# A change to a kernel

A Trainium2 kernel in raw Bass. Each change is traced through the code before it is run; then its result is given, and at the end why.

## The inputs

The reference program's inputs, by name, type and shape:

~~~text
x: float32 [4, 256, 128]
ctx_1024: float32 [4, 256, 128]
L0_attn_qkv_w: float32 [384, 128]
L0_attn_temperature: float32 [16, 1, 1]
L0_attn_proj_w: float32 [128, 128]
L0_attn_proj_b: float32 [128]
L0_xattn_Wq: float32 [128, 128]
L0_xattn_bq: float32 [128]
L0_xattn_Wk: float32 [128, 128]
L0_xattn_bk: float32 [128]
L0_xattn_Wv: float32 [128, 128]
L0_xattn_bv: float32 [128]
L0_xattn_Er: float32 [256, 8]
L0_ffn_router_w: float32 [128, 8]
L0_ffn_router_b: float32 [8]
L0_ffn_w1: float32 [8, 128, 1024]
L0_ffn_b1: float32 [8, 1024]
L0_ffn_w2: float32 [8, 512, 128]
L0_ffn_b2: float32 [8, 128]
~~~

## The kernel

This version passes the check below. Parts that the changes do not touch are left out, as marked.

~~~python
from contextlib import ExitStack
import concourse.bass as bass
from concourse import mybir
FP32 = mybir.dt.float32
BF16 = mybir.dt.bfloat16
I32 = mybir.dt.int32
U32 = mybir.dt.uint32
ALU = mybir.AluOpType
ACT = mybir.ActivationFunctionType
AX = mybir.AxisListType
NB, NT, C = 4, 256, 128
H, D = 16, 8
P = 128
TT = NT // P
# ... lines 15 to 17 left out
VW = 32
NTERM = 6
SR = NTERM * D
# ... lines 21 to 25 left out
NTILE = NB * TT + E - 1
LN_EPS = 1e-5
MASKED = -1e30
ROW = C + 1
REGION = NB * NT
NMORE = NTILE - E
PARKED = NMORE + 1
OUTS = 4
BLANK_PIECES, BLANK_ROWS = 4, 9
WARMING = {"nm1": 15, "x2T": 2, "lg": 6, "rk": 4}
AT_ONCE = 2
AT_START = (5, 1, 14)
# ... lines 38 to 69 stand in the diff
    B.tr3.3 B.sc4.3 W.v3.0 W.v4.0 B.x2T.2 B.sh3.3 B.tr4.3 B.sc5.3 B.sh4.3 B.lg.2 B.tr5.3 W.v5.0 B.sc6.3 B.sh5.3
    B.tr6.3 B.sc7.3 B.pv0.3 B.sh6.3 B.tr7.3 B.rk.2 B.sh7.3 B.nm0.3 B.pv1.3 B.nm1.3 B.ln2.3 B.x2T.3 B.lg.3 B.rk.3
""")
A_FILLS = {"A1.qkv": ("qkv0", "qkv1"), "A1.qkT": ("qkT",), "A2.pv1": ("pv0",), "A2.nm0": ("norm0",), "A2.k2T": ("k2T",),
           "A2.pv3": ("pv1",), "A2.nm1": ("norm1",), "A2.oT": ("oT",), "A2.proj": ("proj",), "A2.x1T": ("x1T",),
           "A2.q2T": ("q2T",), "A1.shT0": ("shiftT0",), "A1.shT1": ("shiftT1",)}
B_FILLS = {"B.v": ("v",), **{f"B.tr{q}": (f"tr{q}",) for q in range(NQB)}, "B.pv0": ("pv0",), "B.pv1": ("pv1",),
           "B.nm0": ("norm0",), "B.nm1": ("norm1",), "B.x2T": ("x2T",), "B.lg": ("logits",), "B.rk": ("ranks",)}
def fills(table):
    return [(b, f) for stage, step, b in ORDER for f in table.get(f"{stage}.{step}", ())]
IN_A = {use: n + 1 for n, use in enumerate(fills(A_FILLS))}
IN_B = {use: n + 1 for n, use in enumerate(fills(B_FILLS))}
SCORES = [(name, b, int(step[len(name):])) for stage, step, b in ORDER for name in (step.rstrip("0123456789"),)
          if (stage, name) in (("A1", "d"), ("A2", "st"))]
# ... lines 84 to 86 left out
def pace_points():
    points, last = {}, None
    for stage, step, b in ORDER:
        name, index = step.rstrip("0123456789"), step[len(step.rstrip("0123456789")):]
        if stage == "W":
            points[step] = last
        elif (stage, step) in PACED_BY or (stage, name) in PACED_BY:
# ... lines 94 to 106 left out
def a_full(b, use):
    return IN_A[b, use]
def b_full(b, use):
    return IN_B[b, use]
def build(nc, x_rows, x_cols, ctx_cols, wqkv_t, temperature, wproj_t, proj_b, wq_t, bq, wk_t, bk, wv_t, bv,
          er_t, router_w, router_b, w1, b1_cols, w2, b2, out):
    ctx = ExitStack()
    with ctx:
# ... lines 115 to 132 left out
        before = sb("before", [P, P], BF16)
# ... lines 134 to 138 left out
        wqkv = sb("wqkv", [P, 3 * C])
# ... lines 140 to 155 left out
        xT = sb("xT", [P, NT])
        x_tok = sb("x_tok", [P, TT, C])
        xpb = sb("xpb", [P, TT, C])
        qkv = sb("qkv", [P, TT, 3 * C])
        sq = sb("sq", [P, 4, C], BF16)
        n2 = sb("n2", [P, 4])
        n2c = sb("n2c", [P, 4])
        rn = sb("rn", [P, 4])
        qkT = sb("qkT", [P, 2, NT])
        restA = sb("restA", [P, 2, NT])
        qkn = restA[:, :, :].rearrange("p w t -> p (w t)").rearrange("p (t w d h) -> p t w d h", t=TT, w=2, d=D)
        SpA = sb("SpA", [P, 3, 2, NT], BF16)
        V1 = sb("V1", [P, TT, H, VW])
        QS0 = sb("QS0", [P, H, NT], BF16)
        KS0 = sb("KS0", [P, H // 2, NT], BF16)
# ... lines 171 to 182 left out
        st1 = sb("st1", [P, TT, 6])
# ... lines 184 to 187 left out
        x1T = sb("x1T", [P, NT])
# ... lines 189 to 192 left out
        V2 = sb("V2", [P, TT, H, VW])
# ... lines 194 to 214 left out
        st2 = sb("st2", [P, TT, 6])
# ... lines 216 to 219 left out
        x2T = sb("x2T", [P, NT])
# ... lines 221 to 256 left out
        blank = w1_sb[:, 3:5, :].rearrange("p e t -> p (e t)")[:, 0:BLANK_ROWS * ROW].rearrange("p (r c) -> p r c", c=ROW)
        flatP1 = P1[:, :, :, :, :].rearrange("p g k h q -> p (g k h q)")
        flatP2b = P2b[:, :, :, :].rearrange("p k h q -> p (k h q)")
        PICKS = 3 * H * SR
        picks = flatP2b[:, 0:PICKS].bitcast(BF16)
        pick_q, pick_k = (picks[:, i * PICKS:(i + 1) * PICKS].rearrange("p (w j m) -> p w j m", w=3, m=2 * SR) for i in range(2))
# ... lines 263 to 266 left out
        K_BLOCKS = ((0, 2, 5, 1), (1, 0, 6, 5), (2, 1, 2, 1))
        def picked_blocks(table, part, g, first, past, step):
            blocks = table[:, part, :, g * SR:(g + 1) * SR].rearrange("p j (k d) -> p j k d", d=D)[:, :, first:past:step, :]
            of_heads = identb[:, :].rearrange("p (d g j) -> p g j d", g=2, d=D)[:, g, :, :]
            return blocks, of_heads.unsqueeze(2).broadcast_to(blocks.shape)
        odd_rows = sb("odd_rows", [P, 1])
# ... lines 273 to 281 left out
        xg, = rooms(KZr, ((NTILE, ROW),))
        act_, xgT, y, res3, early_rows, slot_no, at_slot, xb2 = rooms(flatP1, ((2, F), (2, P), (OUTS, C), (2, C), (AT_ONCE, ROW), (AT_ONCE, P), (AT_ONCE * TT, P), (2, C)))
# ... lines 284 to 289 left out
        st3 = sb("st3", [P, 2, 6])
        mv3 = sb("mv3", [P, 2, 2])
        ve3 = sb("ve3", [P, 2])
        rs3 = sb("rs3", [P, 2])
        token = sb("token", [P, NTILE], I32)
        SA = pb("SA", [P, 2, 512])
        MA = pb("MA", [P, 512])
        SB = pb("SB", [P, 4, 512])
# ... lines 298 to 309 stand in the diff
            "oh_ok", "slot_ok", "row_known", "te_ok", "scat", "bias_in", "more_cols_ok", "more_in0", "more_in1", "more_in2", "more_in3", "more_in4", "more_in5", "more_in6", "xb2_ok",
            "early_in", "slot_no_ok", "at_slot_ok", "xg_in0", "xg_in1", "xg_in2", "xg_in3", "xgT_full", "xgT_ok", "gate_full", "up_full", "sg_ok", "act_ok", "down_full", "res3_ok", "st3_ok", "mv3_ok",
            "ve3_ok", "rs3_ok", "x3_ok", "o_out0", "o_out1", "o_out2", "o_out3",
        )}
        block = ctx.enter_context(nc.Block())
        def scattered(b):
            return 16 * BLANK_PIECES + 16 * TT * b
        def wait(eng, name, value):
            if not (value <= 0):
                eng.wait_ge(s[name], value)
        def turns(steps):
            for stage, step, b in ORDER:
                name, index = step.rstrip("0123456789"), step[len(step.rstrip("0123456789")):]
# ... lines 323 to 331 left out
            return next(g_ for g_ in XG_GROUPS if g_[1] <= j < g_[2])
        def wait_rows(eng, j):
            name, first, past = group_of(j)
            wait(eng, name, 16 * (past - first))
        @block.sync
        def _(sp):
# ... lines 338 to 344 stand in the diff
            load(rb_row[:, :], router_b.partition_broadcast(P), "c_in")
            load(bq_col[:, :], bq.unsqueeze(1), "c_in")
            load(bk_col[:, :], bk.unsqueeze(1), "c_in")
            load(wproj[:, :], wproj_t, "w_in")
            load(wq[:, :], wq_t, "w_in")
            load(wk[:, :], wk_t, "w_in")
            load(wv[:, :], wv_t, "w_in")
            load(wr[:, :], router_w, "w_in")
            load(er[:, :], er_t, "er_in")
            load(bias_cols[:, :, :], b1_cols, "bias_in")
            Q_ROWS = (((0, 3, 0),), ((5, 1, 1),), ((3, 2, 1),))
            K_ROWS = (((2, 3, 0),), ((5, 1, 1),), ((0, 2, 1),))
            def write_parts(dst, Sp, which, rows, name):
                for at, n, first in rows:
                    src = Sp[:, 0, which, :].unsqueeze(1).broadcast_to([P, n, NT]) if n == 3 else Sp[:, first:first + n, which, :]
                    load(dst[which, at:at + n].rearrange("w p t -> p w t"), src, name)
            def stack(parts, which):
                return parts[which].rearrange("w (d h) t -> (w d) h t", h=H)
            def half_stack(parts, which, g):
                return parts[which].rearrange("w (d g j) t -> g (w d) j t", g=2, j=H // 2)[g]
            def next_x(b):
                if b + 1 < NB:
                    sp.wait_ge(s["ma_full"], a_full(b, "qkv1"))
# ... lines 368 to 372 left out
            def q_k_out(b):
                if b == 0:
                    return
                wait(sp, "qs_in", (b - 1) * 64)
                for part in range(3):
                    sp.wait_ge(s["spa_ok"], 3 * b + part + 1)
# ... lines 379 to 382 left out
            def q_k_in(b):
# ... lines 384 to 386 left out
                sp.wait_ge(s["pa_out"], b * 96)
# ... lines 388 to 392 left out
            def shift_rows(b, a):
                sp.wait_ge(s["ma_free"], a_full(b, f"shiftT{a}"))
# ... lines 395 to 400 left out
            def residual_in(b):
                wait(sp, "xpb_ok", b)
# ... lines 403 to 407 left out
            def cross_keys(b):
                wait(sp, "kz_in", b * 32)
                for part in range(3):
                    sp.wait_ge(s["spk_ok"], 3 * b + part + 1)
# ... lines 412 to 420 left out
            def cross_queries(b):
                wait(sp, "qz_in", b * 32)
                wait(sp, "qh_in", b * 32)
                for part in range(3):
                    sp.wait_ge(s["spq_ok"], 3 * b + part + 1)
# ... lines 426 to 443 left out
            sp.wait_ge(s["sc_full"], NQB * (NB - 1))
            load(b2_row[:, :, :].rearrange("p e c -> p (e c)"), b2.rearrange("e c -> (e c)").partition_broadcast(P), "bias_in")
            sp.wait_ge(s["ma_full"], a_full(NB - 1, "pv1"))
            sp.wait_ge(s["scat"], scattered(NB - 1))
            for e in range(AT_ONCE):
                load(early_rows[:, e, :], sorted_x[e * REGION:e * REGION + SLOTS, :], "early_in")
            sp.wait_ge(s["scat"], scattered(NB))
            for e in range(E):
                load(xg[:, e, :], sorted_x[e * REGION:e * REGION + SLOTS, :], group_of(e)[0])
            sp.wait_ge(s["st_full"], 16 * NB)
            sp.wait_ge(s["sc_full"], NQB * NB)
# ... lines 455 to 459 left out
            def more_weights(d):
                e = sp.value_load(tile_e[0:1, d:d + 1], min_val=0, max_val=E - 1)
                load(more_w1[d], one(w1[bass.ds(e, 1)]), f"more_in{d}")
                load(more_w2[d], one(w2[bass.ds(e, 1)]), f"more_in{d}")
                load(more_b2[:, d, :], one(b2[bass.ds(e, 1), :]).partition_broadcast(P), f"more_in{d}")
# ... lines 465 to 473 left out
        def _(pool):
            n = [0]
            def link(ins):
                ins.then_inc(s["pchain"], 1)
                n[0] += 1
                pool.wait_ge(s["pchain"], n[0])
            g = nc.gpsimd
            link(g.memset(half[:, :], -0.5))
            link(g.memset(ident[:, :], 0.0))
            g.affine_select(out=ident[:, :], in_=ident[:, :], compare_op=ALU.not_equal, fill=1.0,
# ... lines 484 to 502 stand in the diff
                    wait(pool, *pace_point(step))
            def blank_store(b, k):
                paced(f"bl{k}")
                pool.dma_start(store[k], blank.rearrange("p r c -> p (r c)").unsqueeze(1).broadcast_to(store[k].shape)).then_inc(s["scat"], 16)
            def picks_of_both(b, k):
                paced(f"pk{k}")
                link(g.memset(wide_picks.bitcast(U32), 0))
                of_heads = identb[:, :].rearrange("p (d h) -> p h d", h=H)
                for part, first, past, step in ((0, 0, 3, 1), (1, 3, 6, 2), (2, 4, 5, 1)):
                    for at in (0, 64):
                        blocks = pick_both[:, part, :, at:at + SR].rearrange("p h (k d) -> p h k d", d=D)[:, :, first:past:step, :]
                        link(g.tensor_copy(blocks, of_heads.unsqueeze(2).broadcast_to(blocks.shape)))
                pool.sem_inc(s["both_ok"], 1)
# ... lines 516 to 522 left out
            def down_weights(b, e):
                paced(f"v{e}")
                if e < 6:
                    pool.wait_ge(s["st_full"], 16 * NB)
                pool.dma_start(w2_sb[:, e, :, :], w2[e]).then_inc(s["bigw"], 16)
            def late_constants(b):
# ... lines 529 to 531 left out
                link(g.affine_select(out=before[:, :], in_=before[:, :], compare_op=ALU.is_gt, fill=0.0,
                                     base=0, pattern=[[1, P]], channel_multiplier=-1))
                link(g.iota(x2[:, :, C], pattern=[[P, TT]], base=-NT, channel_multiplier=1, allow_small_or_imprecise_dtypes=True))
                link(g.iota(expert_row[:, :], pattern=[[REGION, E]], base=0, channel_multiplier=0, allow_small_or_imprecise_dtypes=True))
                link(g.iota(iota_e[:, :], pattern=[[1, E]], base=-E, channel_multiplier=0, allow_small_or_imprecise_dtypes=True))
                link(g.iota(iota_t[:, :], pattern=[[1, NMORE]], base=0, channel_multiplier=0, allow_small_or_imprecise_dtypes=True))
                g.iota(iota_c[:, :], pattern=[[SLOTS, NTK - 1]], base=SLOTS, channel_multiplier=0, allow_small_or_imprecise_dtypes=True).then_inc(s["consts"], 1)
            def words(tile):
                return tile[:, :, :].rearrange("p h t -> p (h t)").bitcast(U32)
            def second_stacks():
                link(g.memset(words(QS1), 0))
                link(g.memset(words(KS1), 0))
                g.memset(words(KS1[96:97, :, :]), 0x3F803F80).then_inc(s["stack_fill"], 1)
                pool.wait_ge(s["stack_fill"], 1)
            def cross_key_rows():
                link(g.memset(words(KZ), 0))
                link(g.memset(words(QH0), 0))
                g.memset(words(KS2), 0).then_inc(s["kz_fill"], 1)
                pool.wait_ge(s["kz_fill"], 1)
            def constants(b, k):
                if k == 5:
# ... lines 553 to 559 stand in the diff
                        for blk, w in enumerate((1, 2, 0, 0, 0, 1)):
                            pool.dma_start(ErS[half_ + D * blk:half_ + D * blk + D, at:at + NT], er_parts[:, w, :]).then_inc(s["er_stacked"], 16)
                        pool.dma_start(ErS[half_ + SR:half_ + SR + 1, NT + at:NT + at + 140], er_mask[:, NT:NT + 140]).then_inc(s["er_stacked"], 16)
# ... lines 563 to 568 stand in the diff
                if b > 0:
                    wait(pool, "ma_free", a_full(b - 1, "proj"))
                g.tensor_tensor(out=xpb[:, :, :], in0=x_tok[:, :, :],
                                in1=pbias[:, :].unsqueeze(1).broadcast_to([P, TT, C]), op=ALU.add).then_inc(s["xpb_ok"], 1)
            def root2(b, _):
                if b == NB - 1:
                    pool.wait_ge(s["ma_full"], a_full(b, "pv1"))
                    g.iota(slot_no[:, :, :], pattern=[[REGION, AT_ONCE], [1, P]], base=0, channel_multiplier=0, allow_small_or_imprecise_dtypes=True)\
                        .then_inc(s["slot_no_ok"], 1)
                    pool.wait_ge(s["slot_no_ok"], 1)
                root(rs2[:, :], ve2[:, :], "ve2_ok", "rs2_ok", b + 1)
            def scatter_rows(b):
                if b == NB - 1:
                    pool.wait_ge(s["early_in"], 16 * AT_ONCE)
                pool.wait_ge(s["slot_ok"], b + 1)
                for i in range(TT):
                    pool.indirect_dma_start(out=sorted_x, out_offset=bass.IndirectOffsetOnAxis(ap=slot[:, i:i + 1], axis=0),
# ... lines 586 to 592 stand in the diff
                ("B", "rk"): scatter_rows, ("W", "bl"): blank_store, ("W", "u"): up_weights, ("W", "pk"): picks_of_both, ("W", "v"): down_weights,
            })
            def root3(j, par):
                pool.wait_ge(s["ve3_ok"], j + 1)
                g.tensor_tensor(out=rs3[:, par:par + 1], in0=ve3[:, par:par + 1], in1=half[:, 0:1], op=ALU.pow).then_inc(s["rs3_ok"], 1)
            def rows_home(j, par):
                pool.wait_ge(s["x3_ok"], j + 1)
                pool.indirect_dma_start(out=out.rearrange("b t c -> (b t) c"),
                                        out_offset=bass.IndirectOffsetOnAxis(ap=token[:, j:j + 1], axis=0),
                                        in_=y[:, j % OUTS, :], in_offset=None, bounds_check=NB * NT - 1, oob_is_err=False)\
# ... lines 603 to 612 left out
        def _(act):
# ... lines 614 to 616 left out
            def a_out(b, use, dst, src):
                wait(act, "ma_full", a_full(b, use))
                copy(dst, src).then_inc(s["ma_free"], 1)
            def b_out(b, use, dst, src):
                wait(act, "mb_full", b_full(b, use))
                copy(dst, src).then_inc(s["mb_free"], 1)
# ... lines 623 to 628 stand in the diff
                    for k in range(2):
                        ins = a.activation(sq[:, 2 * i + k, :], qkv[:, i, k * C:(k + 1) * C], ACT.Square,
                                           accum_out=n2[:, 2 * i + k:2 * i + k + 1])
                ins.then_inc(s["n2_ok"], 1)
            def qkT_out(b):
                wait(act, "spa_ok", 3 * b)
                a_out(b, "qkT", qkT[:, :, :], MA[:, :].rearrange("p (w t) -> p w t", w=2))
            def stacked(b, hp):
                if hp == 0:
                    act.wait_ge(s["stack0_fill"], 1)
                    act.wait_ge(s["odd_ok"], 1)
                act.wait_ge(s["ex_full"], hp + 1)
                room = SB[:, hp % 4, :]
                copy(QS0[0:SR, column_a(0, hp), :], room[0:SR, 0:NT])
                a.activation(QS0[0:2 * SR, column_a(1, hp), :], room[0:2 * SR, 0:NT], ACT.Copy, scale=odd_rows[0:2 * SR, :])
                copy(KS0[0:2 * SR, hp, :], room[0:2 * SR, NT:2 * NT]).then_inc(s["ex_out"], 1)
# ... lines 645 to 650 stand in the diff
                wait(act, f"m_out{a}", b * 16)
                a_out(b, f"shiftT{a}", nmT[:, a, :], MAb[0:TT * H // 2, 0:P])
            def exp1(b, u):
                hp, kt = divmod(u, 2)
                grp, i = divmod(hp, 2)
                act.wait_ge(s["st_full"], b * 16 + u + 1)
                if u == 8:
                    act.wait_ge(s["ma_full"], a_full(b, "pv0"))
                a.activation(P1[:, grp % 2, kt, 2 * i:2 * i + 2, :].rearrange("p h t -> p (h t)"),
                             SA[:, bank_a("st", b, u), :], ACT.Exp).then_inc(s["exp1"], 1)
            def weighed1(b, grp):
                if grp % 2:
                    a_out(b, f"pv{grp // 2}", OT1[:, :], MA[:, :])
            def first_heads(b, n):
# ... lines 665 to 668 left out
                copy(to[0:SR, :, 0:64:2], room[0:SR, :, 0:64:2])
                copy(to[64:64 + SR, :, 1:64:2], room[64:64 + SR, :, 1:64:2]).then_inc(s["first_ok"], 1)
            def rough(qb):
                return Sm if qb in (2, 3) else Sb
            def copy_scores(b, qb):
# ... lines 674 to 682 left out
                copy(rough(qb)[:, qb % 2, :], SB[:, banks_b(qb)[0], :]).then_inc(s["copied"], 1)
            def exp2(b, qb):
                act.wait_ge(s["shifted"], b * NQB + qb + 1)
                qs, at = slice(QB * (qb % 4), QB * (qb % 4) + QB), banks_b(qb)[0]
                if qb < 4:
                    a.activation(P2a[:, :, qs], SB[:, at, :].rearrange("p (h q) -> p h q", h=H), ACT.Exp)\
                        .then_inc(s["exp2"], 1)
                else:
                    a.activation(P2b[:, :, :, qs].rearrange("p k h q -> p (k h) q"),
                                 SB[:, at:at + 2, :].rearrange("p k (h q) -> p (k h) q", h=H), ACT.Exp).then_inc(s["exp2"], 1)
            def cross_query_rows(b, k):
# ... lines 694 to 699 stand in the diff
                for g in range(2):
                    blocks, of_heads = picked_blocks(pick_q, part, g, begin, past, step)
                    ins = copy(blocks, of_heads)
            ins.then_inc(s["pick_q_ok"], 1)
            turns({
                ("A1", "qkv"): qkv_out, ("A1", "qkT"): qkT_out, ("A1", "ex"): stacked, ("A1", "vcp"): values, ("A1", "shT"): shifts, ("A1", "k"): cross_query_rows,
                ("A2", "st"): exp1, ("A2", "pv"): weighed1,
                ("A2", "oT"): lambda b: a_out(b, "oT", O1T[:, :], MA[:, 0:NT]),
                ("A2", "x1T"): lambda b: a_out(b, "x1T", x1T[:, :], MA[:, 0:NT]),
                ("B", "gt"): first_heads, ("B", "sc"): copy_scores, ("B", "sh"): exp2,
                ("B", "pv"): lambda b, qt: b_out(b, f"pv{qt}", OT2[:, :], MB[:, :]),
                ("B", "x2T"): lambda b: b_out(b, "x2T", x2T[:, :], MB[:, 0:NT]),
# ... lines 712 to 715 left out
            def rows_out(j, par):
                wait(act, "up_full", j - 1)
                act.wait_ge(s["xgT_full"], j + 1)
                copy(xgT[:, par, :], (MA, MB)[par][:, 0:P]).then_inc(s["xgT_ok"], 1)
# ... lines 720 to 737 left out
        def _(dve):
            v = nc.vector
            n = [0]
            def link(ins):
                ins.then_inc(s["dchain"], 1)
                n[0] += 1
                dve.wait_ge(s["dchain"], n[0])
            def part_ok(ins, name, number):
                ins.then_inc(s[name], 1)
                wait(dve, name, number)
            def words(tile):
                return tile[:, :, :].rearrange("p h t -> p (h t)").bitcast(U32)
            TWO_ONES = 0x3F803F80
            v.memset(early[:, :], 0.0).then_inc(s["fill"], 1)
            v.memset(two_ones[:, :].bitcast(U32), TWO_ONES).then_inc(s["pattern_ok"], 1)
# ... lines 753 to 763 stand in the diff
            def value_ones(values_, name):
                link(v.memset(values_[:, :, :, :], 0.0))
                v.memset(values_[:, :, :, D:D + 1], 1.0).then_inc(s[name], 1)
            def split_er():
                link(v.memset(ErS[:, :].bitcast(U32), 0))
                link(v.memset(er_mask[:, :], MASKED))
# ... lines 770 to 775 left out
            def later_query_rows():
                v.memset(words(QZ), TWO_ONES).then_inc(s["qz_fill"], 1)
            def small_constants():
                link(v.memset(parity[:, :], 0.0))
                link(v.memset(parity[0:64, 0:NT:2], 1.0))
                link(v.memset(parity[64:128, 1:NT:2], 1.0))
                v.memset(ones_b[:, :], 1.0).then_inc(s["fill"], 1)
                dve.wait_ge(s["consts"], 2)
                link(v.memset(cnt[:, :], 0.0))
                for one_ in sums:
                    ins = v.memset(one_[:, :], 0.0)
# ... lines 787 to 794 stand in the diff
                part_ok(v.tensor_copy(p[1], rest), ready, 3 * b + 2)
                v.tensor_tensor(out=p[2], in0=rest, in1=p[1], op=ALU.subtract).then_inc(s[ready], 1)
            def layer_norm(b, r, st, mv, ve, rs, dst, ntiles, ve_ok, rs_ok, done):
                for t in range(ntiles):
                    link(v.bn_stats(st[:, t, :], r[:, t, :]))
                v.memset(pad[:, :], 0.0)
                for t in range(ntiles):
                    ins = v.bn_aggr(mv[:, t, :], st[:, t, :])
                link(ins)
                v.tensor_scalar(ve[:, :], mv[:, :, 1], LN_EPS, None, ALU.add).then_inc(s[ve_ok], 1)
                wait(dve, rs_ok, b + 1)
                for t in range(ntiles):
                    ins = v.tensor_scalar(dst[:, t, 0:C], r[:, t, :], mv[:, t, 0:1], rs[:, t:t + 1], ALU.subtract, ALU.mult)
                ins.then_inc(s[done], 1)
            def normalise(box, rden, dst):
# ... lines 810 to 821 stand in the diff
                                           in1=trow[:, :, :].rearrange("p d h -> p h d"), op0=ALU.mult, op1=ALU.mult)
                    ins = v.tensor_scalar(qkn[:, i, 1, :, :].rearrange("p d h -> p h d"),
                                          qkv[:, i, C:2 * C].rearrange("p (h d) -> p h d", d=D),
                                          rn[:, 2 * i + 1:2 * i + 2], None, ALU.mult)
                ins.then_inc(s["qkn_ok"], 1)
            def split_q_k(b):
                dve.wait_ge(s["ma_free"], a_full(b, "qkT"))
                if b == 1:
                    dve.wait_ge(s["ex_full"], H // 2)
                if b > 1:
                    wait(dve, "pa_out", (b - 1) * 96)
                split([SpA[:, k, :, :] for k in range(3)], qkT[:, :, :], restA[:, :, :], "spa_ok", b)
# ... lines 834 to 838 left out
            def norm1(b, pair):
                dve.wait_ge(s["ma_full"], a_full(b, f"norm{pair}"))
                normalise(MA[:, :].rearrange("p (q h w) -> p q h w", q=TT, w=VW), rden1[:, :, :],
                          O1[:, :, 64 * pair:64 * pair + 64].rearrange("p q (h d) -> p q h d", d=D)).then_inc(s["ma_free"], 1)
            def residual1(b):
                dve.wait_ge(s["ma_full"], a_full(b, "proj"))
                dve.wait_ge(s["xpb_ok"], b + 1)
                v.tensor_tensor(out=res1[:, :, :], in0=MA[:, 0:NT].rearrange("p (t c) -> p t c", t=TT), in1=xpb[:, :, :],
                                op=ALU.add).then_inc(s["ma_free"], 1)
            def ln1(b, _):
                dve.wait_ge(s["ma_free"], a_full(b, "proj"))
                layer_norm(b, res1, st1, mv1, ve1, rs1, x1s[b % 2], TT, "ve1_ok", "rs1_ok", "x1_ok")
            def keys2(b):
                if b == 0:
                    dve.wait_ge(s["c_in"], 16 * 5)
                dve.wait_ge(s["ma_full"], a_full(b, "k2T"))
                v.tensor_scalar(qk2T[:, 1, :], MA[:, 0:NT], bk_col[:, :], None, ALU.add).then_inc(s["ma_free"], 1)
                dve.wait_ge(s["ma_free"], a_full(b, "k2T"))
                wait(dve, "pk_out", b * 48)
                split([SpB[:, k, 1, :] for k in range(3)], qk2T[:, 1, :], restB[:, 1, :], "spk_ok", b)
            def queries2(b):
                if b == 0:
                    dve.wait_ge(s["c_in"], 16 * 5)
                dve.wait_ge(s["ma_full"], a_full(b, "q2T"))
                v.tensor_scalar(qk2T[:, 0, :], MA[:, 0:NT], bq_col[:, :], float(D) ** -0.5, ALU.add, ALU.mult)\
                    .then_inc(s["ma_free"], 1)
                dve.wait_ge(s["ma_free"], a_full(b, "q2T"))
# ... lines 866 to 872 left out
            def one_half(b, q):
                z = Zs[b % 2][:, :, q]
                v.tensor_tensor(out=z, in0=z, in1=parity[:, q].unsqueeze(1).broadcast_to([P, H, q.stop - q.start]), op=ALU.mult).then_inc(s["z_ok"], 1)
            def last_heads(b, n):
# ... lines 877 to 881 left out
                v.tensor_copy(to[64:64 + SR, :, 1:64:2], room[64:64 + SR, :, 1:64:2]).then_inc(s["last_ok"], 1)
# ... lines 883 to 903 left out
            def ln2(b, _):
# ... lines 905 to 937 left out
            dve.sem_inc(s["mb_free"], 1)
# ... lines 939 to 941 left out
                ("B", "v"): values2, ("B", "gt"): last_heads, ("B", "build"): first_queries, ("B", "rest"): other_queries, ("B", "sc"): max_tiles, ("B", "tr"): maxima2, ("B", "nm"): norm2,
# ... lines 943 to 953 left out
            v.scalar_tensor_tensor(out=tile_row[:, :], in0=iota_t[:, :], scalar=float(SLOTS), in1=skipped[:, :],
                                   op0=ALU.mult, op1=ALU.add).then_inc(s["row_known"], 1)
# ... lines 956 to 967 left out
            def glu(j, par):
                wait(dve, "down_full", j - 1)
                dve.wait_ge(s["up_full"], j + 1)
                for k in range(F // P):
                    q = slice(k * P, (k + 1) * P)
                    dve.wait_ge(s["sg_ok"], j * (F // P) + k + 1)
                    ins = v.scalar_tensor_tensor(out=act_[:, par, q], in0=UP[par][0][:, q], scalar=column(j, k),
                                                 in1=sg[:, par, q], op0=ALU.add, op1=ALU.mult)
                ins.then_inc(s["act_ok"], 1)
# ... lines 977 to 982 left out
            def residual3(j, par):
# ... lines 984 to 986 left out
                v.tensor_tensor(out=res3[:, par, :], in0=SB[:, 2 + par, 0:C], in1=xb2[:, par, :], op=ALU.add).then_inc(s["res3_ok"], 1)
                dve.wait_ge(s["res3_ok"], j + 1)
                v.bn_stats(st3[:, par, :], res3[:, par, :]).then_inc(s["st3_ok"], 1)
                dve.wait_ge(s["st3_ok"], j + 1)
                v.memset(pad[:, :], 0.0)
                v.bn_aggr(mv3[:, par, :], st3[:, par, :]).then_inc(s["mv3_ok"], 1)
                dve.wait_ge(s["mv3_ok"], j + 1)
                v.tensor_scalar(ve3[:, par:par + 1], mv3[:, par, 1:2], LN_EPS, None, ALU.add).then_inc(s["ve3_ok"], 1)
            def norm3(j, par):
                wait(dve, f"o_out{j % OUTS}", 16 * (j // OUTS))
                dve.wait_ge(s["rs3_ok"], j + 1)
                name, first, past = group_of(j)
# ... lines 999 to 1018 left out
        def _(pe):
            mm = nc.tensor.matmul
            def tr(dst, src, idn):
                return nc.tensor.transpose(dst, src, idn)
            def a_box(b, use):
                wait(pe, "ma_free", a_full(b, use) - 1)
            def b_box(b, use):
                wait(pe, "mb_free", b_full(b, use))
            def stay_busy(n):
                for _ in range(n):
                    mm(SB[:, 3, :], identb[:, :], identb[:, :].unsqueeze(1).broadcast_to([P, 4, P]), start=True, stop=True)
            def project_x(b):
                if b == 0:
                    stay_busy(AT_START[0])
# ... lines 1033 to 1040 stand in the diff
                pe.wait_ge(s["qkn_ok"], b + 1)
                a_box(b, "qkT")
                for w in range(2):
                    for i in range(TT):
                        last = tr(MA[:, w * NT + i * P:w * NT + (i + 1) * P], qkn[:, i, w, :, :].rearrange("p d h -> p (d h)"), ident[:, :])
                last.then_inc(s["ma_full"], 1)
            def stack_heads(b, hp):
                wait(pe, "ex_out", hp - 3)
                if hp == 0:
                    pe.wait_ge(s["pick_q_ok"], 1)
                    pe.wait_ge(s["pick_k_ok"], 1)
                room = SB[:, hp % 4, :]
                for part in range(3):
                    if hp == 0:
                        pe.wait_ge(s["spa_ok"], part + 1)
                    for which, table in ((0, pick_q), (1, pick_k)):
                        last = mm(room[0:2 * SR, which * NT:(which + 1) * NT], table[:, part, hp, :], SpA[:, part, which, :],
                                  start=(part == 0 and which == 0), stop=(part == 2 and which == 1), skip_group_check=True)
# ... lines 1059 to 1065 left out
            def scores1(b, u):
# ... lines 1067 to 1069 left out
                if b > 0 and u == 0:
                    pe.wait_ge(s["qs_in"], b * 64)
# ... lines 1072 to 1076 left out
            def transpose_shifts(b, a):
                pe.wait_ge(s["negm1_ok"], b * 16 + 8 * a + 8)
                a_box(b, f"shiftT{a}")
                tr(MAb[0:TT * H // 2, 0:P], negm1[:, a, :, :, :].rearrange("p q g j -> p (q g j)"), identb[:, :]).then_inc(s["ma_full"], 1)
            def scores_t(b, u):
# ... lines 1082 to 1085 left out
                mm(SA[:, bank, :], KSs[b % 2][:, hp, kt * P:(kt + 1) * P], QSs[b % 2][:, column_a(0, hp):column_a(1, hp) + 1:4, :], start=True, stop=True).then_inc(s["st_full"], 1)
            def weigh1(b, grp):
                if grp == 0:
                    pe.wait_ge(s["v1_ok"], b + 1)
# ... lines 1090 to 1097 left out
                if grp % 2:
                    last.then_inc(s["ma_full"], 1)
            def transpose_o(b, pair):
# ... lines 1101 to 1105 left out
                last.then_inc(s["ma_full"], 1)
# ... lines 1107 to 1110 left out
            def o_to_cols(b):
                a_box(b, "oT")
                transpose_rows(O1).then_inc(s["ma_full"], 1)
            def project_o(b):
# ... lines 1115 to 1117 left out
                last.then_inc(s["ma_full"], 1)
            def x1_to_cols(b):
                pe.wait_ge(s["x1_ok"], b + 1)
                a_box(b, "x1T")
                transpose_rows(x1s[b % 2]).then_inc(s["ma_full"], 1)
            def project_q2(b):
                a_box(b, "q2T")
                mm(MA[:, 0:NT], wq[:, :], x1T[:, :], start=True, stop=True).then_inc(s["ma_full"], 1)
            def project_k2(b):
                pe.wait_ge(s["cT_in"], b * 16 + 16)
                a_box(b, "k2T")
                mm(MA[:, 0:NT], wk[:, :], cT[:, :], start=True, stop=True).then_inc(s["ma_full"], 1)
# ... lines 1130 to 1134 left out
            def stack_queries(b, n):
                if n == 0:
                    pe.wait_ge(s["both_ok"], 1)
                    pe.wait_ge(s["exp1"], 16 * NB)
# ... lines 1139 to 1141 left out
                for part in range(3):
                    if n == 0:
                        pe.wait_ge(s["spq_ok"], 3 * b + part + 1)
# ... lines 1145 to 1150 left out
            def scores2(b, qb):
                if qb == 0:
                    cross_constants(b)
                    pe.wait_ge(s["kz_in"], b * 32 + (64 if b == NB - 1 else 32))
# ... lines 1155 to 1161 left out
                if b == NB - 1 and qb == 4:
                    pe.wait_ge(s["z_ok"], 2 * NB - 1)
# ... lines 1164 to 1234 left out
            def cross_constants(b):
                if b == 0:
                    pe.wait_ge(s["fill"], 3)
                    pe.wait_ge(s["er_stacked"], 16 * 14)
            def first_weights(b):
                if b == 0:
                    pe.wait_ge(s["w_in"], 16 * 5)
                    pe.wait_ge(s["fill"], 1)
                    pe.wait_ge(s["stack0_fill"], 1)
            def keep_busy(b, step):
                if b == NB - 1:
                    pe.wait_ge(s["ma_free"], len(IN_A))
# ... lines 1247 to 1361 left out
~~~

## The check

Each version is built for the chip and then run in the instruction-level simulator with its race detector on. The run must end, and the outputs must be finite and agree with the reference within bounds. A version can fail by a data race, a semaphore race, a deadlock, NaN or inf, wrong values, a read of memory that it has not written, or a refusal by the build. The simulator fills memory that was never written with NaN and refuses most reads of bytes that still belong to an earlier tile. The race detector takes semaphore waits and drains, with what follows from them, as order. Queue order serves between TensorE's matmuls and transposes, except in the row-tile case below; on another engine it does not order a compute instruction's write after an earlier compute instruction's read, whatever the distance. It also counts as data races, when nothing orders them, two engines on one PSUM bank and 32-partition quadrant, reads included; two matmuls from different row tiles of one tiling mode into one bank and quadrant; and two Pool instructions in which different Q7 cores both read or both write the same 16 partitions, the cores being counted from each operand's start partition. A wait on an engine's compute instruction covers its earlier compute instructions. Most reads of SBUF or PSUM bytes last written under another tensor's name are refused, padding included.

## Change 1, to the kernel above

~~~diff
--- before.py
+++ after.py
@@ -38,32 +38,32 @@
 def steps_of(text):
     return tuple((stage, step, int(batch)) for stage, step, batch in (x.split(".") for x in text.split()))
 ORDER = steps_of("""
-    A1.qkv.0 A1.vcp.0 A1.k1.1 A1.qkn.0 W.bl0.0 W.bl1.0 W.bl2.0 W.bl3.0 A1.qkT.0 A1.k5.0 A1.k2.0 A1.qkv.1 A1.ex0.0
-    A1.ex1.0 A1.d0.0 A1.d1.0 A1.ex2.0 A1.ex3.0 A2.cx.0 A1.d2.0 A1.d3.0 A2.xpb.0 A1.d4.0 A1.d5.0 A1.ex4.0 A1.d6.0
-    A1.d7.0 A1.ex5.0 A1.d8.0 A1.d9.0 A1.shT0.0 A1.shin0.0 A1.ex6.0 A1.d10.0 A1.d11.0 A1.ex7.0 A1.d12.0 A1.d13.0
-    W.v6.0 A1.d14.0 A1.d15.0 A1.shT1.0 A1.qkn.1 A2.st0.0 A1.k4.0 A2.st1.0 A1.qkT.1 A2.st2.0 A2.st3.0 A2.st4.0
-    A2.st5.0 A1.k6.0 A2.st6.0 A2.st7.0 A1.qsin.1 A2.pv0.0 A2.pv1.0 A2.st8.0 A2.st9.0 A2.k2T.0 A2.st10.0 A2.st11.0
-    A2.nm0.0 A2.st12.0 A1.k3.1 A2.st13.0 A2.st14.0 W.u0.0 A2.st15.0 A2.pv2.0 A2.pv3.0 A1.d0.1 A1.d1.1 A1.d2.1
-    A1.d3.1 A2.nm1.0 A1.d4.1 A1.vcp.1 A1.d5.1 A2.oT.0 A1.d6.1 A2.proj.0 A1.d7.1 A2.ln1.0 A1.k0.1 B.v.0 A1.qkv.2
-    A1.shT0.1 A1.shin0.1 A2.x1T.0 A2.q2T.0 A1.d8.1 A1.d9.1 A1.d10.1 A1.d11.1 A1.d12.1 A1.d13.1 A1.d14.1 A1.d15.1
-    A1.qkn.2 A2.st0.1 A2.st1.1 A1.shT1.1 A1.shin1.1 B.build.0 A2.st2.1 A2.st3.1 A2.st4.1 A2.st5.1 A2.st6.1 A1.qkT.2
-    A2.st7.1 B.rest.0 A2.pv0.1 A2.pv1.1 A2.st8.1 A2.cx.1 B.sc0.0 A2.nm0.1 A2.st9.1 A2.st10.1 B.tr0.0 B.sc1.0
-    A2.st11.1 A2.st12.1 W.u1.0 W.v7.0 B.sc2.0 A1.qsin.2 B.tr1.0 A2.xpb.1 A2.st13.1 A2.st14.1 A2.k2T.1 A2.st15.1
-    B.sc3.0 B.tr2.0 B.sh0.0 A2.pv2.1 A2.pv3.1 B.sh1.0 A1.d0.2 B.tr3.0 A1.d1.2 A2.nm1.1 A1.d2.2 B.sc4.0 B.sh2.0
-    A2.oT.1 B.sh3.0 A1.d3.2 B.tr4.0 A2.proj.1 A2.ln1.1 B.sc5.0 B.pv0.0 A1.d4.2 A2.x1T.1 A1.d5.2 B.sh4.0 B.nm0.0
-    A2.q2T.1 A1.d6.2 A1.d7.2 B.tr5.0 A1.vcp.2 A1.qkv.3 B.sc6.0 B.sh5.0 A1.d8.2 A1.d9.2 B.tr6.0 A1.qkn.3 B.sc7.0
-    A1.d10.2 B.sh6.0 A1.shT0.2 A1.shin0.2 B.tr7.0 A1.d11.2 A1.d12.2 A2.xpb.2 B.sh7.0 A1.d13.2 A1.d14.2 B.build.1
-    B.pv1.0 A1.d15.2 A2.st0.2 B.nm1.0 A2.st1.2 A2.st2.2 B.ln2.0 B.v.1 A2.st3.2 W.u2.0 A1.shT1.2 A1.shin1.2 B.sc0.1
-    B.rest.1 A2.st4.2 A2.st5.2 A2.pv0.2 A2.st6.2 B.x2T.0 A2.st7.2 B.sc1.1 A2.cx.2 B.lg.0 A2.pv1.2 B.tr0.1 B.sc2.1
-    B.tr1.1 A2.st8.2 A2.st9.2 B.sh0.1 B.rk.0 A1.qkT.3 B.sh1.1 B.sc3.1 B.tr2.1 A2.nm0.2 A2.st10.2 B.sc4.1 A1.qsin.3
-    A2.st11.2 A2.st12.2 B.tr3.1 W.u3.0 A2.k2T.2 W.pk0.0 A2.st13.2 B.sh2.1 W.u4.0 A2.st14.2 B.sh3.1 A2.st15.2 B.tr4.1
-    A2.pv2.2 B.sc5.1 A2.pv3.2 B.sh4.1 B.tr5.1 A2.nm1.2 A1.d0.3 A1.d1.3 A2.oT.2 A1.d2.3 A2.proj.2 A2.ln1.2 B.sc6.1
-    B.sh5.1 B.pv0.1 A1.d3.3 A1.d4.3 A2.x1T.2 B.nm0.1 A2.q2T.2 A1.d5.3 B.tr6.1 A1.d6.3 A1.vcp.3 B.sc7.1 A1.d7.3
-    B.tr7.1 A1.d8.3 B.sh6.1 A1.d9.3 B.sh7.1 A1.d10.3 A1.shT0.3 A1.shin0.3 A1.d11.3 A1.d12.3 B.pv1.1 A1.d13.3
-    A1.d14.3 B.v.2 B.build.2 B.nm1.1 B.rest.2 A1.d15.3 B.sc0.2 B.sc1.2 B.tr0.2 A2.st0.3 B.sc2.2 A2.st1.3 B.tr1.2
-    A2.st2.3 B.sc3.2 B.tr2.2 B.sh0.2 B.sh1.2 B.ln2.1 A2.st3.3 B.tr3.2 A1.shT1.3 A1.shin1.3 A2.st4.3 B.sc4.2 A2.st5.3
-    A2.pv0.3 B.x2T.1 A2.st6.3 A2.st7.3 B.lg.1 B.sh2.2 B.sh3.2 B.tr4.2 A2.st8.3 A2.st9.3 A2.xpb.3 A2.pv1.3 B.rk.1
-    B.sc5.2 A2.st10.3 B.pv0.2 A2.cx.3 A2.nm0.3 B.sh4.2 B.tr5.2 A2.k2T.3 A2.st11.3 A2.st12.3 B.sh5.2 B.sc6.2
+    A1.qkv.0 A1.qkn.0 A1.k1.1 A1.k7.0 W.bl0.0 W.bl1.0 W.bl2.0 W.bl3.0 A1.qkT.0 A1.vcp.0 A1.k0.0 A1.k4.0 A1.k6.0
+    A1.k5.0 A1.k2.0 A1.ex0.0 A1.ex1.0 A1.d0.0 A1.d1.0 A1.ex2.0 A1.ex3.0 A1.qkv.1 A2.cx.0 A1.d2.0 A1.d3.0 A2.xpb.0
+    A1.d4.0 A1.d5.0 A1.ex4.0 A1.d6.0 A1.d7.0 A1.ex5.0 A1.d8.0 A1.d9.0 A1.shT0.0 A1.shin0.0 A1.ex6.0 A1.d10.0
+    A1.d11.0 A1.ex7.0 A1.d12.0 A1.d13.0 W.v6.0 A1.d14.0 A1.d15.0 A1.shT1.0 A1.qkn.1 A2.st0.0 A2.st1.0 A1.qkT.1
+    A2.st2.0 A2.st3.0 A2.st4.0 A2.st5.0 A2.st6.0 A2.st7.0 A1.qsin.1 A2.pv0.0 A2.pv1.0 A2.st8.0 A2.st9.0 A2.k2T.0
+    A2.st10.0 A2.st11.0 A2.nm0.0 A2.st12.0 A1.k3.1 A2.st13.0 A2.st14.0 W.u0.0 A2.st15.0 A2.pv2.0 A2.pv3.0 A1.d0.1
+    A1.d1.1 A1.d2.1 A1.d3.1 A2.nm1.0 A1.d4.1 A1.vcp.1 A1.d5.1 A2.oT.0 A1.d6.1 A2.proj.0 A1.d7.1 A2.ln1.0 A1.k8.1
+    B.v.0 A1.qkv.2 A1.shT0.1 A1.shin0.1 A2.x1T.0 A2.q2T.0 A1.d8.1 A1.d9.1 A1.d10.1 A1.d11.1 A1.d12.1 A1.d13.1
+    A1.d14.1 A1.d15.1 A1.qkn.2 A2.st0.1 A2.st1.1 A1.shT1.1 A1.shin1.1 B.build.0 A2.st2.1 A2.st3.1 A2.st4.1 A2.st5.1
+    A2.st6.1 A1.qkT.2 A2.st7.1 B.rest.0 A2.pv0.1 A2.pv1.1 A2.st8.1 A2.cx.1 B.sc0.0 A2.nm0.1 A2.st9.1 A2.st10.1
+    B.tr0.0 B.sc1.0 A2.st11.1 A2.st12.1 W.u1.0 W.v7.0 B.sc2.0 A1.qsin.2 B.tr1.0 A2.xpb.1 A2.st13.1 A2.st14.1
+    A2.k2T.1 A2.st15.1 B.sc3.0 B.tr2.0 B.sh0.0 A2.pv2.1 A2.pv3.1 B.sh1.0 A1.d0.2 B.tr3.0 A1.d1.2 A2.nm1.1 A1.d2.2
+    B.sc4.0 B.sh2.0 A2.oT.1 B.sh3.0 A1.d3.2 B.tr4.0 A2.proj.1 A2.ln1.1 B.sc5.0 B.pv0.0 A1.d4.2 A2.x1T.1 A1.d5.2
+    B.sh4.0 B.nm0.0 A2.q2T.1 A1.d6.2 A1.d7.2 B.tr5.0 A1.vcp.2 A1.qkv.3 B.sc6.0 B.sh5.0 A1.d8.2 A1.d9.2 B.tr6.0
+    A1.qkn.3 B.sc7.0 A1.d10.2 B.sh6.0 A1.shT0.2 A1.shin0.2 B.tr7.0 A1.d11.2 A1.d12.2 A2.xpb.2 B.sh7.0 A1.d13.2
+    A1.d14.2 B.build.1 B.pv1.0 A1.d15.2 A2.st0.2 B.nm1.0 A2.st1.2 A2.st2.2 B.ln2.0 B.v.1 A2.st3.2 W.u2.0 A1.shT1.2
+    A1.shin1.2 B.sc0.1 B.rest.1 A2.st4.2 A2.st5.2 A2.pv0.2 A2.st6.2 B.x2T.0 A2.st7.2 B.sc1.1 A2.cx.2 B.lg.0 A2.pv1.2
+    B.tr0.1 B.sc2.1 B.tr1.1 A2.st8.2 A2.st9.2 B.sh0.1 B.rk.0 A1.qkT.3 B.sh1.1 B.sc3.1 B.tr2.1 A2.nm0.2 A2.st10.2
+    B.sc4.1 A1.qsin.3 A2.st11.2 A2.st12.2 B.tr3.1 W.u3.0 A2.k2T.2 W.pk0.0 A2.st13.2 B.sh2.1 W.u4.0 A2.st14.2 B.sh3.1
+    A2.st15.2 B.tr4.1 A2.pv2.2 B.sc5.1 A2.pv3.2 B.sh4.1 B.tr5.1 A2.nm1.2 A1.d0.3 A1.d1.3 A2.oT.2 A1.d2.3 A2.proj.2
+    A2.ln1.2 B.sc6.1 B.sh5.1 B.pv0.1 A1.d3.3 A1.d4.3 A2.x1T.2 B.nm0.1 A2.q2T.2 A1.d5.3 B.tr6.1 A1.d6.3 A1.vcp.3
+    B.sc7.1 A1.d7.3 B.tr7.1 A1.d8.3 B.sh6.1 A1.d9.3 B.sh7.1 A1.d10.3 A1.shT0.3 A1.shin0.3 A1.d11.3 A1.d12.3 B.pv1.1
+    A1.d13.3 A1.d14.3 B.v.2 B.build.2 B.nm1.1 B.rest.2 A1.d15.3 B.sc0.2 B.sc1.2 B.tr0.2 A2.st0.3 B.sc2.2 A2.st1.3
+    B.tr1.2 A2.st2.3 B.sc3.2 B.tr2.2 B.sh0.2 B.sh1.2 B.ln2.1 A2.st3.3 B.tr3.2 A1.shT1.3 A1.shin1.3 A2.st4.3 B.sc4.2
+    A2.st5.3 A2.pv0.3 B.x2T.1 A2.st6.3 A2.st7.3 B.lg.1 B.sh2.2 B.sh3.2 B.tr4.2 A2.st8.3 A2.st9.3 A2.xpb.3 A2.pv1.3
+    B.rk.1 B.sc5.2 A2.st10.3 B.pv0.2 A2.cx.3 A2.nm0.3 B.sh4.2 B.tr5.2 A2.k2T.3 A2.st11.3 A2.st12.3 B.sh5.2 B.sc6.2
     A2.st13.3 A2.st14.3 A2.pv2.3 A2.st15.3 W.v0.0 B.tr6.2 B.sc7.2 W.v1.0 A2.pv3.3 B.nm0.2 B.sh6.2 A2.nm1.3 B.tr7.2
     A2.oT.3 B.sh7.2 A2.proj.3 B.pv1.2 A2.ln1.3 W.v2.0 A2.x1T.3 B.nm1.2 A2.q2T.3 B.v.3 B.gt0.3 B.sc0.3 B.ln2.2
     B.gt1.3 B.tr0.3 B.sc1.3 B.sc2.3 B.sh0.3 W.u5.0 W.u6.0 B.rest.3 B.tr1.3 W.u7.0 B.sc3.3 B.tr2.3 B.sh1.3 B.sh2.3
@@ -298,12 +298,13 @@
         MB = pb("MB", [P, 512])
         MAb = MA[:, :].bitcast(BF16)
         MBb = MB[:, :].bitcast(BF16)
+        FIRST = SB[:, 2, :]
         UP = ([SA[:, 0, :], SA[:, 1, :]], [SB[:, 0, :], SB[:, 1, :]])
         s = {n: sem(n) for n in (
             "wqkv_in", "w_in", "temp_in", "c_in", "er_in", "fill", "stack0_fill", "picks_clear", "pick_q_ok", "pick_k_ok", "odd_ok", "ex_full", "ex_out", "v1_fill", "ident_ok", "consts", "er_split", "er_stacked", "bigw",
             "dchain", "pchain",
             "ma_full", "ma_free", "mb_full", "mb_free",
-            "xT_in", "xtok_in", "n2_ok", "n2c_ok", "rn_ok", "qkn_ok", "v1_ok", "xpb_ok", "spa_ok", "pa_out", "qs_in",
+            "xT_in", "tile1_ok", "xtok_in", "n2_ok", "n2c_ok", "rn_ok", "qkn_ok", "v1_ok", "xpb_ok", "spa_ok", "pa_out", "qs_in",
             "stack_fill", "sa_full", "negm1_ok", "m_out0", "m_out1", "m_in0", "m_in1", "st_full", "exp1", "ve1_ok", "rs1_ok", "x1_ok",
             "cT_in", "spk_ok", "spq_ok", "pk_out", "pq_out", "pattern_ok", "z_fill", "qz_fill", "kz_fill", "qh_fill", "kz_in", "qh_in", "qz_in", "z_ok", "both_ok", "gt_full0", "gt_full1", "first_ok", "last_ok", "sc_full", "copied", "maxed", "shifted",
             "exp2", "ve2_ok", "rs2_ok", "x2_ok",
@@ -338,7 +339,6 @@
             def load(dst, src, name):
                 sp.dma_start(dst, src).then_inc(s[name], 16)
             load(xT[:, :], x_cols[0], "xT_in")
-            load(wqkv[:, :], wqkv_t, "wqkv_in")
             load(temp[:, :], temperature.partition_broadcast(P), "temp_in")
             load(pbias[:, :], proj_b.partition_broadcast(P), "c_in")
             load(bv_row[:, :], bv.partition_broadcast(P), "c_in")
@@ -484,19 +484,20 @@
                             base=0, pattern=[[-1, P]], channel_multiplier=1).then_inc(s["ident_ok"], 1)
             pool.wait_ge(s["ident_ok"], 1)
             g.tensor_copy(identb[:, :], ident[:, :]).then_inc(s["consts"], 1)
-            link(g.memset(QS0[:, :, :].rearrange("p h t -> p (h t)").bitcast(U32), 0))
-            link(g.memset(KS0[:, :, :].rearrange("p h t -> p (h t)").bitcast(U32), 0))
-            g.memset(KS0[96:97, :, :].rearrange("p h t -> p (h t)").bitcast(U32), 0x3F803F80).then_inc(s["stack0_fill"], 1)
-            pool.wait_ge(s["stack0_fill"], 1)
-            link(g.memset(odd_rows[:, :], 1.0))
-            g.affine_select(out=odd_rows[:, :], in_=odd_rows[:, :], compare_op=ALU.is_gt, fill=0.0,
-                            base=1 - SR, pattern=[[0, 1]], channel_multiplier=1).then_inc(s["odd_ok"], 1)
-            pool.wait_ge(s["odd_ok"], 1)
             link(g.memset(V1[:, :, :, :], 0.0))
             g.memset(V1[:, :, :, D:D + 1], 1.0).then_inc(s["v1_fill"], 1)
             pool.wait_ge(s["v1_fill"], 1)
-            link(g.memset(blank, 0.0))
-            link(g.iota(blank[:, :, C:ROW], pattern=[[0, BLANK_ROWS], [0, 1]], base=NB * NT, channel_multiplier=1, allow_small_or_imprecise_dtypes=True))
+            link(g.memset(QS0[:, :, :].rearrange("p h t -> p (h t)").bitcast(U32), 0))
+            link(g.memset(KS0[:, :, :].rearrange("p h t -> p (h t)").bitcast(U32), 0))
+            def first_fills():
+                g.memset(KS0[96:97, :, :].rearrange("p h t -> p (h t)").bitcast(U32), 0x3F803F80).then_inc(s["stack0_fill"], 1)
+                pool.wait_ge(s["stack0_fill"], 1)
+                link(g.memset(odd_rows[:, :], 1.0))
+                g.affine_select(out=odd_rows[:, :], in_=odd_rows[:, :], compare_op=ALU.is_gt, fill=0.0,
+                                base=1 - SR, pattern=[[0, 1]], channel_multiplier=1).then_inc(s["odd_ok"], 1)
+                pool.wait_ge(s["odd_ok"], 1)
+                link(g.memset(blank, 0.0))
+                link(g.iota(blank[:, :, C:ROW], pattern=[[0, BLANK_ROWS], [0, 1]], base=NB * NT, channel_multiplier=1, allow_small_or_imprecise_dtypes=True))
             store = sorted_x.rearrange("(p k m r) c -> k p m (r c)", p=P, k=BLANK_PIECES, r=BLANK_ROWS)
             def paced(step):
                 if pace_point(step):
@@ -553,7 +554,7 @@
                     second_stacks()
                 if k == 2:
                     cross_key_rows()
-                if k == 0:
+                if k == 8:
                     g.memset(words(QH1), 0).then_inc(s["qh_fill"], 1)
                     pool.wait_ge(s["er_split"], 1)
                     for half_, at in ((0, 0), (64, 1)):
@@ -563,6 +564,13 @@
             def root(dst, src, needs, ready, count):
                 wait(pool, needs, count)
                 g.tensor_tensor(out=dst, in0=src, in1=half[:, 0:src.shape[1]], op=ALU.pow).then_inc(s[ready], 1)
+            def root_norms(b):
+                if b > 0:
+                    root(rn[:, :], n2c[:, :], "n2c_ok", "rn_ok", TT + b)
+                    return
+                for i in range(TT):
+                    root(rn[:, 2 * i:2 * i + 2], n2c[:, 2 * i:2 * i + 2], "n2c_ok", "rn_ok", i + 1)
+                first_fills()
             def add_bias(b):
                 pool.wait_ge(s["xtok_in"], b * 16 + 16)
                 pool.wait_ge(s["c_in"], 16 * 5)
@@ -586,7 +594,7 @@
                                             in_=x2[:, i, :], in_offset=None).then_inc(s["scat"], 16)
             turns({
                 ("A1", "qkT"): late_constants, ("A1", "k"): constants,
-                ("A1", "qkn"): lambda b: root(rn[:, :], n2c[:, :], "n2c_ok", "rn_ok", b + 1),
+                ("A1", "qkn"): root_norms,
                 ("A2", "xpb"): add_bias,
                 ("A2", "ln"): lambda b, _: root(rs1[:, :], ve1[:, :], "ve1_ok", "rs1_ok", b + 1),
                 ("B", "ln"): root2,
@@ -623,6 +631,13 @@
             def qkv_out(b):
                 wait(act, "qkn_ok", b)
                 wait(act, "v1_ok", b)
+                if b == 0:
+                    act.wait_ge(s["ma_full"], a_full(b, "qkv0"))
+                    for k in range(2):
+                        ins = a.activation(sq[:, k, :], MA[:, k * C:(k + 1) * C], ACT.Square, accum_out=n2[:, k:k + 1])
+                    ins.then_inc(s["n2_ok"], 1)
+                    a_out(b, "qkv0", qkv[:, 0, :], MA[:, 0:3 * C])
+                    return
                 for i in range(TT):
                     a_out(b, f"qkv{i}", qkv[:, i, :], MA[:, 0:3 * C])
                     act.wait_ge(s["ma_free"], a_full(b, f"qkv{i}"))
@@ -645,6 +660,7 @@
             def values(b):
                 if b == 0:
                     act.wait_ge(s["v1_fill"], 1)
+                    act.wait_ge(s["ma_free"], a_full(b, "qkv1"))
                 a.activation(V1[:, :, :, 0:D], qkv[:, :, 2 * C:3 * C].rearrange("p t (h d) -> p t h d", d=D), ACT.Copy)\
                     .then_inc(s["v1_ok"], 1)
             def shifts(b, a):
@@ -694,6 +710,7 @@
                 if k == 1:
                     act.wait_ge(s["pattern_ok"], 1)
                     copy(Z[:, :, :].rearrange("p h t -> p (h t)").bitcast(FP32), two_ones[:, :].broadcast_to([P, H * NT // 2])).then_inc(s["z_fill"], 1)
+            a.dma_start(wqkv[:, :], wqkv_t).then_inc(s["wqkv_in"], 16)
             act.wait_ge(s["picks_clear"], 1)
             act.wait_ge(s["consts"], 1)
             for part, begin, past, step in Q_BLOCKS:
@@ -753,11 +770,13 @@
             v.memset(picks.bitcast(U32), 0).then_inc(s["picks_clear"], 1)
             dve.wait_ge(s["picks_clear"], 1)
             dve.wait_ge(s["consts"], 1)
-            for part, begin, past, step in K_BLOCKS:
-                for g in range(2):
-                    blocks, of_heads = picked_blocks(pick_k, part, g, begin, past, step)
-                    ins = v.tensor_copy(blocks, of_heads)
-            ins.then_inc(s["pick_k_ok"], 1)
+            def pick_keys(parts):
+                for part, begin, past, step in parts:
+                    for g in range(2):
+                        blocks, of_heads = picked_blocks(pick_k, part, g, begin, past, step)
+                        ins = v.tensor_copy(blocks, of_heads)
+                return ins
+            pick_keys(K_BLOCKS[0:2])
             dve.wait_ge(s["temp_in"], 16)
             link(v.reciprocal(temp[:, :], temp[:, :]))
             link(v.tensor_scalar(trow[:, :, :], temp[:, :].unsqueeze(1).broadcast_to([P, D, H]), 1.0 / D, None, ALU.mult))
@@ -787,8 +806,8 @@
                 link(ins)
                 link(v.tensor_copy(start[:, :], expert_row[:, :]))
             def constants(b, k):
-                if k not in (1, 2, 5):
-                    {0: split_er, 3: small_constants, 4: lambda: value_ones(V2, "fill"), 6: later_query_rows}[k]()
+                if k not in (1, 2, 5, 8):
+                    {7: lambda: pick_keys(K_BLOCKS[2:3]).then_inc(s["pick_k_ok"], 1), 0: split_er, 3: small_constants, 4: lambda: value_ones(V2, "fill"), 6: later_query_rows}[k]()
             def split(p, whole, rest, ready, b):
                 part_ok(v.tensor_copy(p[0], whole), ready, 3 * b + 1)
                 link(v.tensor_tensor(out=rest, in0=whole, in1=p[0], op=ALU.subtract))
@@ -810,12 +829,33 @@
                 link(v.reciprocal(rden, box[:, :, :, D]))
                 return v.tensor_tensor(out=dst, in0=box[:, :, :, 0:D],
                                        in1=rden.unsqueeze(3).broadcast_to([P, box.shape[1], box.shape[2], D]), op=ALU.mult)
+            def first_norms():
+                dve.wait_ge(s["ma_full"], a_full(0, "qkv1"))
+                v.tensor_copy(qkv[:, 1, :], FIRST[:, 0:3 * C]).then_inc(s["tile1_ok"], 1)
+                wait(dve, "tile1_ok", 1)
+                dve.sem_inc(s["ma_free"], 1)
+                dve.wait_ge(s["n2_ok"], 1)
+                v.tensor_scalar(n2c[:, 0:2], n2[:, 0:2], 1e-24, None, ALU.max).then_inc(s["n2c_ok"], 1)
+                for k in range(2):
+                    half_ = qkv[:, 1, k * C:(k + 1) * C]
+                    ins = v.scalar_tensor_tensor(out=sq[:, 2 + k, :], in0=half_, scalar=1.0, in1=half_, op0=ALU.mult, op1=ALU.mult,
+                                                 accum_out=n2[:, 2 + k:3 + k])
+                link(ins)
+                v.tensor_scalar(n2c[:, 2:4], n2[:, 2:4], 1e-24, None, ALU.max).then_inc(s["n2c_ok"], 1)
             def clamp_norms(b):
+                if b == 0:
+                    first_norms()
+                    return
                 dve.wait_ge(s["n2_ok"], b + 1)
                 v.tensor_scalar(n2c[:, :], n2[:, :], 1e-24, None, ALU.max).then_inc(s["n2c_ok"], 1)
             def scale_q_k(b):
-                dve.wait_ge(s["rn_ok"], b + 1)
+                if b == 0:
+                    dve.wait_ge(s["ma_free"], a_full(b, "qkv1"))
+                else:
+                    dve.wait_ge(s["rn_ok"], TT + b)
                 for i in range(TT):
+                    if b == 0:
+                        dve.wait_ge(s["rn_ok"], i + 1)
                     v.scalar_tensor_tensor(out=qkn[:, i, 0, :, :].rearrange("p d h -> p h d"),
                                            in0=qkv[:, i, 0:C].rearrange("p (h d) -> p h d", d=D),
                                            scalar=rn[:, 2 * i:2 * i + 1],
@@ -1033,8 +1073,9 @@
                     pe.wait_ge(s["wqkv_in"], 16)
                 pe.wait_ge(s["xT_in"], b * 16 + 16)
                 for i in range(TT):
-                    a_box(b, f"qkv{i}")
-                    mm(MA[:, 0:3 * C], xT[:, i * P:(i + 1) * P], wqkv[:, :], start=True, stop=True).then_inc(s["ma_full"], 1)
+                    if b > 0:
+                        a_box(b, f"qkv{i}")
+                    mm((FIRST if b == 0 and i == 1 else MA)[:, 0:3 * C], xT[:, i * P:(i + 1) * P], wqkv[:, :], start=True, stop=True).then_inc(s["ma_full"], 1)
                     if b == 0:
                         stay_busy(AT_START[i + 1])
             def transpose_q_k(b):
~~~

### Trace

1. The hunks.
- ORDER: `A1.qkn.0` moves to second place, `A1.vcp.0` after `A1.qkT.0`, `A1.qkv.1` after `A1.ex3.0`. k0, k4 and k6 move early. k7 and k8 are new.
- `FIRST = SB[:, 2, :]` (third bank of SB) and the semaphore `tile1_ok` are added.
- SP no longer loads `wqkv`.
- Pool prelude: V1 is filled first, QS0/KS0 are zeroed next. The `KS0[96:97]`, `odd_rows` and `blank` fills go into `first_fills`.
- Pool constants: the QH1/ErS block moves from k 0 to k 8.
- `root_norms`: two roots for b=0, then `first_fills()`. Count `TT + b` for later batches. It is wired to `A1.qkn`.
- ACT `qkv_out(0)`: two Squares straight from MA, one copy of tile 0.
- ACT `values(0)` waits on `ma_free`. ACT issues the `wqkv` DMA.
- DVE: `pick_keys` is split, the third part runs at k7. `first_norms` is new. `scale_q_k` has new waits.
- PE: b=0 drops `a_box`, and tile 1 goes to FIRST.

2. Numbering of the A fills. The new ORDER gives qkv0.0=1, qkv1.0=2, qkT.0=3, qkv0.1=4, qkv1.1=5. PE raises `ma_full` to 1 with the MA matmul and to 2 with the FIRST matmul. The Trainium skill, "TensorE: Matmul & The Clock Gate", states that matmuls start and finish in program order, so value 1 means MA and value 2 means FIRST.

3. Can a wait on `ma_free` be met by the wrong increment? Two unordered increments now exist: ACT's `a_out(b, "qkv0", ...)` and `dve.sem_inc(s["ma_free"], 1)`. A wait for 1 would be ambiguous. The two that existed, `a_box(0, "qkv1")` and ACT's wait inside the tile loop, are skipped for b=0. The remaining waits are `a_box(0, "qkT")` (3−1=2), `scale_q_k(0)` (2) and `values(0)` (2). All need both increments. The third increment comes from `qkT_out(0)`, after `ma_full` 3, which PE issues after its wait for 2. The bare `sem_inc` follows `wait(dve, "tile1_ok", 1)`, so the copy is complete when it fires. No ambiguity remains.

4. PSUM banks. ACT alone reads MA after `ma_full` 1. DVE reads SB bank 2 after `ma_full` 2. `stay_busy` writes `SB[:, 3, :]`, a third bank. The next MA write is the qkT transposes, behind `ma_free` 2, which includes ACT's copy and so its earlier Squares. The next write of bank 2 is `stack_heads` hp=2, later on PE than `pe.wait_ge(s["qkn_ok"], b + 1)`, and `qkn_ok` comes from a DVE instruction after the FIRST copy. The width is 3·C = 384 fp32, under 512. No bank is shared by two engines at once.

5. Norm counts.
- `n2_ok`: 1 for b=0, so b=1 reaches 2 = b+1, b=3 reaches 4.
- `n2c_ok`: 1 and 2 in `first_norms`, then 3, 4, 5 = TT+b.
- `rn_ok`: 1, 2, then 3, 4, 5, matching `TT + b` in `scale_q_k`.
- ACT writes `sq[:, 0:2]` and `n2[:, 0:2]`, DVE writes columns 2 and 3.
- `link(ins)` orders the accumulator writes before the read of `n2[:, 2:4]`.
- In b=1, ACT overwrites `sq`, `n2` and `qkv` after `qkn_ok` 1 and `v1_ok` 1.
- The b=1 clamp writes `n2c` after DVE waited `rn_ok` 2. The b=1 root writes `rn` after `n2c_ok` 3, which covers DVE's reads of `rn`.
The counts agree on every trip.

6. New operands. The Square reads fp32 PSUM and writes bf16 SBUF with an fp32 accumulator. The DVE copy has one PSUM input. The `scalar_tensor_tensor` has two SBUF inputs, both at partition 0. Whether the builder accepts `accum_out` here beside a bf16 output, and which reduction it applies, the Trainium skill does not say, so nothing is concluded from it. The `wqkv` DMA is a plain fp32 copy from the ACT queue, adds 16, and PE still waits `wqkv_in` 16.

7. Neighbours of the moved Pool block. The Pool stream at `A1.qkn.0` runs:
- wait `n2c_ok` 1; `tensor_tensor(out=rn[:, 0:2], ...)`, increments `rn_ok`
- wait `n2c_ok` 2; `tensor_tensor(out=rn[:, 2:4], ...)`, increments `rn_ok`
- `g.memset(KS0[96:97, :, :]...)`, increments `stack0_fill`

The two roots start at partition 0 on all operands, so each 16-partition group belongs to the same core in both, and they do not clash. In each root, partitions 96–111 of `rn` are written by core 6 (96/16). The memset starts at partition 96, so, counted from its start partition, core 0 writes partition 96. Two different cores write the same 16-partition group, which the check counts as a data race unless a wait orders them.

8. Is the memset ordered after the roots? `root` ends in `.then_inc(s[ready], 1)` with no Pool wait on `rn_ok`. `first_fills` has no wait before its first instruction, and `pool.wait_ge(s["stack0_fill"], 1)` comes after it. The last wait ahead of the memset is `n2c_ok` 2. DVE raises that in `first_norms` after waits on `ma_full`, `tile1_ok`, `n2_ok` and `dchain`, none of which follows a root; its first `rn_ok` wait is in `scale_q_k`, later. The Trainium skill, "GPSIMD Engine Reference", warns that consecutive Pool instructions are no barrier between Q7 cores: each core starts the next instruction when its own share is done. Before the change this memset directly followed `link(g.memset(KS0...))`, whose `pchain` wait drained Pool. That link stayed in the prelude. It still orders the two KS0 writes, but it lies before the roots. The pair root/memset is unordered on every schedule.

9. Rest of `first_fills`. The wait on `stack0_fill` covers the roots too, so `odd_rows` and `blank` are ordered. `blank` is written and linked at `A1.qkn.0`, ahead of `W.bl0.0` in Pool's order. ACT `stacked` still waits `stack0_fill` and `odd_ok` at hp=0, and PE's `first_weights` waits `stack0_fill`.

10. Deadlock? Pool's roots need `n2c_ok`. DVE needs `ma_full` 2 and `n2_ok` 1. ACT needs `picks_clear`, `consts` and `ma_full` 1. PE needs `wqkv_in`, whose DMA ACT issues before those waits. None of these needs `stack0_fill` or `odd_ok` in the printed lines. `pick_k_ok` comes at k7, before `A1.ex0.0`, and covers the two earlier parts. `er_split` (k0.0) precedes Pool's wait at k8.1. `fill` keeps the order early, V2, small constants. The pace points, the DVE `turns` table and the body of `split_er` are left out and are not judged. No cycle shows.

11. Weighing. Counts, banks and first writes close in steps 2 to 5, 9 and 10. Step 6 leaves only an unconfirmed question about the builder. Step 8 is certain from the printed lines and falls in the first batch's second step. The forecast is a data race on Pool between the root writing `rn` and the memset of `KS0[96:97]`, with cores 6 and 0 both writing partitions 96–111.

Verdict before the run: it fails with a data race (chance of passing: 14 in 100).

### Result

The version failed with a data race.

~~~text
RaceCondition: Serialization hazard (Pool instruction with Q7 core 6 writing SBUF partitions 96-111 then Pool instruction with Q7 core 0 writing SBUF partitions 96-111): the earlier instruction is Pool instruction #15 and engine Pool is only synchronized with Pool instructions through #13 when the current instruction issues; two Q7 cores both reading, or both writing, the same 16 SBUF partitions at the same time can corrupt data and hang the Pool engine (seen on trn2 hardware). Make the Pool engine wait for the earlier instruction's completion before it issues the current one.
Earlier instruction:
I-576 :  PL TensorTensor wait:S[n2c_ok]>=2 out=[dt.float32@rn_set+2:[[4, 128], [1, 2]]] in=[dt.float32@n2c_set+2:[[4, 128], [1, 2]], dt.float32@half_set:[[8, 128], [1, 2]]] op=AluOpType.pow  update:S[rn_ok]++1
Current instruction:
I-577 :  PL Memset out=[dt.uint32@KS0_set+98304:[[1024, 1], [1, 1024]]] mode=Const constant=1065369472  update:S[stack0_fill]++1
~~~

## Trying a fix

Steps 7 and 8 found this fault: I-576, the second root writing `rn`, is Pool #15; I-577, the `KS0[96:97]` memset, issues with Pool synchronised only through #13. Cores 6 and 0 both write partitions 96-111. Pool must wait for `rn_ok` to reach `TT` before `first_fills()`.

~~~diff
--- before.py
+++ after.py
@@ -571,4 +571,5 @@
                 for i in range(TT):
                     root(rn[:, 2 * i:2 * i + 2], n2c[:, 2 * i:2 * i + 2], "n2c_ok", "rn_ok", i + 1)
+                pool.wait_ge(s["rn_ok"], TT)
                 first_fills()
             def add_bias(b):
~~~

The two roots of batch 0 raise `rn_ok` to 2, so waiting for `TT` completes both before the memset issues. Their needs do not depend on `first_fills`, so the wait adds no cycle, and the increment to 3 is issued later on Pool. The other printed one-row memset, on KS1, already follows a linked one. What remains is a fault the race hid: the `accum_out` reduction or a left-out line of the reordered stages. Chance of passing: 83 in 100.

The patched version passed the check.

The patched version passed, so one wait on `rn_ok` clears the race and no second fault showed in the check; it was not run on a chip. The patch cures the fault: both roots write partitions 96–111 of `rn`, so count `TT` orders no more than needed. It gives up only the overlap of the roots with the start of the memset. The printed lines show no other place to mend.

## Why change 1 failed

Before the change, the `pchain` wait of `link(g.memset(KS0...))` stood directly ahead of this memset and covered all earlier Pool work. The message says that the hazard can corrupt data and hang Pool on trn2.

The trace in hindsight. The forecast was right, and for the right cause. Steps 7 and 8 decided it, and both hold.

The patched version keeps `accum_out` on `scalar_tensor_tensor`, which settles step 6's doubt for the build and the simulator only. Its run also shows no deadlock from the parts that step 10 left unjudged. Step 5 rested on the left-out DVE `turns` table for the order of `clamp_norms` and `scale_q_k`.

To carry over. When a Pool instruction is moved, compare it with the Pool instructions that now come before and after it, with the cores counted from each operand's start partition. A `link` left behind at the old place no longer covers the new neighbours.
